# A change to a kernel

A Trainium2 kernel in raw Bass. Each change is traced through the code before it is run; then its result is given, and at the end why.

## The inputs

From the reference program:

~~~python
kernel_name = 'mk_seq_preln_d4_jaxref_r8_30f0a4'
~~~

The reference program's inputs, by name, type and shape:

~~~text
L0_attn_x: float32 [16, 256, 128]
L0_attn_gamma: float32 [128]
L0_attn_w_q: float32 [128, 1024]
L0_attn_w_kv: float32 [128, 2048]
L0_attn_null_kv: float32 [16, 4, 64]
L0_attn_q_scale: float32 [64]
L0_attn_k_scale: float32 [64]
L0_attn_w_out: float32 [1024, 128]
L0_ffn_w1: float32 [128, 512]
L0_ffn_b1: float32 [512]
L0_ffn_w2: float32 [512, 128]
L0_ffn_b2: float32 [128]
L1_attn_Wc_down: float32 [128, 64]
L1_attn_Wq_up: float32 [64, 128]
L1_attn_Wkv_up: float32 [64, 16]
L1_attn_Wc_proj: float32 [128, 128]
L1_ffn_w1_w: float32 [512, 128]
L1_ffn_w1_s: float32 [512]
L1_ffn_w2_w: float32 [512, 128]
L1_ffn_w2_s: float32 [512]
L1_ffn_h1_w: float32 [512, 512]
L1_ffn_h1_s: float32 [512]
L1_ffn_h2_w: float32 [512, 512]
L1_ffn_h2_s: float32 [512]
L1_ffn_w3_w: float32 [128, 512]
L1_ffn_w3_s: float32 [128]
L2_attn_W_qkv: float32 [128, 3072]
L2_attn_b_qkv: float32 [3072]
L2_attn_W_out: float32 [1024, 128]
L2_attn_b_out: float32 [128]
L2_ffn_gate_w: float32 [8, 128]
L2_ffn_gate_b: float32 [8]
L2_ffn_w1: float32 [8, 512, 128]
L2_ffn_b1: float32 [8, 512]
L2_ffn_w2: float32 [8, 128, 512]
L2_ffn_b2: float32 [8, 128]
L3_attn_w_in: float32 [384, 128]
L3_attn_b_in: float32 [384]
L3_attn_w_out: float32 [128, 128]
L3_attn_b_out: float32 [128]
L3_ffn_W_r: float32 [128, 128]
L3_ffn_W_k: float32 [128, 128]
L3_ffn_W_v: float32 [128, 128]
L3_ffn_mu_r: float32 [128]
L3_ffn_mu_k: float32 [128]
~~~

## The kernel

This version passes the check below. Parts that the changes do not touch are left out, as marked.

~~~python
from contextlib import ExitStack
import numpy as np
import concourse.bass as bass
from concourse import mybir
ALU = mybir.AluOpType
ACT = mybir.ActivationFunctionType
F32 = mybir.dt.float32
F32R = mybir.dt.float32r
BF16 = mybir.dt.bfloat16
X = mybir.AxisListType.X
NSEQ = 16
NT = 2 * NSEQ
NEG = -1e30
CA, CP, SPAC, OA, PA = (1, 0, 1), (1, 0, 1), 1, 1, 0
GAP = [2, 12, 30, 2]
AFF = (0, 0, 0, 0)
PZ, UZ, SZ, TU = {0: 12, 2: 8}, {0: 18, 2: 14}, {0: 16, 2: 16}, {0: 4, 2: 4}
L1 = 12
MS, MP = 3, 6
P8 = {1: 6, 3: 5}
P0_ = 18
EV = 4
PCOLS = {}
_at = 0
for _n, _w in [("gamma", 1), ("qs", 1), ("ks", 1), ("f_b1", 4), ("f_b2", 1), ("t_s1", 4), ("t_s2", 4),
               ("t_h1", 4), ("t_h2", 4), ("t_s3", 1), ("a2_bq", 8), ("a2_bk", 8), ("a2_bv", 8), ("a2_bo", 1),
               ("m_b1", 32), ("m_b2", 8), ("a3_bv", 1), ("a3_bo", 1), ("mu_r", 1), ("mu_k", 1), ("alibi", 16),
               ("nbias", 32), ("a3_bqk", 256), ("m_gb", 8), ("rev", 8), ("sl128", 16)]:
    PCOLS[_n] = (_at, _w)
    _at += _w
NPC = _at
class Tok:
    __slots__ = ("sem", "val", "used", "dma")
    def __init__(self, sem=None, dma=False):
        self.sem, self.val, self.used, self.dma = sem, 0, False, dma
class Queue:
    def __init__(self, sem):
        self.sem, self.items = sem, []
    def __call__(self, fn, *waits):
        tok = Tok(self.sem)
        self.items.append((fn, flat(waits), tok))
        return tok
    def dma(self, fn, sem, *waits):
        tok = Tok(sem, True)
        self.items.append((fn, flat(waits), tok))
        tok.val = 16
        return tok
    def count(self):
        n = 0
        for _, _, tok in self.items:
            if not tok.dma and tok.used:
                n += 1
                tok.val = n
    def emit(self, eng):
        seen = {}
        for fn, waits, tok in self.items:
            need = {}
            for w in waits:
                need[id(w.sem)] = max(need.get(id(w.sem), (0, None))[0], w.val), w.sem
            for k, (v, sem) in need.items():
                if seen.get(k, 0) < v:
                    eng.wait_ge(sem, v)
# ... lines 63 to 68 left out
def flat(ws):
    out = []
    for w in ws:
        if w is None:
            continue
        if isinstance(w, (list, tuple)):
            out += flat(w)
        else:
            w.used = True
            out.append(w)
    return out
class Buf:
    def __init__(self, ap):
        self.ap, self.free, self.held, self.stamp = ap, [], False, 0
    def done(self, *toks):
        assert self.held
        self.free, self.held = list(toks), False
        Ring.clock += 1
        self.stamp = Ring.clock
class Ring:
    clock = 0
    def __init__(self, aps, name=""):
        self.name = name
        self.bufs = [Buf(a) for a in aps]
    def take(self):
        b = min((b for b in self.bufs if not b.held), key=lambda b: b.stamp, default=None)
        assert b is not None, self.name
        b.held = True
        return b
def drive(gens, starts):
    todo, live, tick = list(zip(starts, gens)), [], 0
    while todo or live:
        while todo and todo[0][0] <= tick:
            live.append(todo.pop(0)[1])
        for g in list(live):
            try:
                next(g)
            except StopIteration:
                live.remove(g)
        tick += 1
def build(nc, t, out, layers=8):
    ctx = ExitStack()
    with ctx:
        def sb(name, shape, dt=F32):
            return ctx.enter_context(nc.sbuf_tensor(name, shape, dt))
        def sem(name):
            return ctx.enter_context(nc.semaphore(name))
        PE, AC, DV, PO, SP = (Queue(sem(f"s_{n}")) for n in ("pe", "act", "dve", "pool", "sp"))
        nsem, loads = [0], []
        def load(dst, src, *waits):
            nsem[0] += 1
            loads.append(SP.dma(lambda e: e.dma_start(dst, src), sem(f"d{nsem[0]}"), *waits))
            return loads[-1]
        XR = sb("XR", [128, NT, 128])
        wA = sb("wA", [128, 2, 4128], F32R)
        wB = sb("wB", [128, 2, 5632], F32R)
        wS = sb("wS", [128, 2, 1456], F32R)
        stg = Ring([sb(f"stg{i}", [128, 512])[:, :] for i in range(2)])
        par = sb("par", [128, NPC])
        ident = sb("ident", [128, 128])
# ... lines 129 to 143 left out
        FW = stage.enter_context(nc.sbuf_tensor("FW", [128, 10784], F32))
        psum = Ring([ctx.enter_context(nc.psum_tensor(f"ps{i}", [128, 512], F32)) for i in range(8)], "psum")
        def pc(name, i=0, w=1):
            return par[:, PCOLS[name][0] + i:PCOLS[name][0] + i + w]
        def copy(q, o, i, *w):
            return q(lambda e: e.tensor_copy(o, i), *w)
        def act(o, i, f, *w, bias=0.0, scale=1.0):
            return AC(lambda e: e.activation(o, i, f, bias=bias, scale=scale), *w)
        def tt(q, o, a, b, op, *w):
            return q(lambda e: e.tensor_tensor(o, a, b, op), *w)
        def ts(q, o, a, s1, op0, *w, s2=None, op1=ALU.bypass):
            return q(lambda e: e.tensor_scalar(o, a, s1, s2, op0, op1), *w)
        def stt(o, a, s, b, op0, op1, *w):
            return DV(lambda e: e.scalar_tensor_tensor(o, a, s, b, op0, op1), *w)
        def mm(o, l, r, *w, start=True, stop=True, skip=False):
            return PE(lambda e: e.matmul(o, l, r, start=start, stop=stop, skip_group_check=skip), *w)
        def mm3(o, L, R, *w, start=True, stop=True):
            mm(o, L[0], R[0], *w, start=start, stop=False)
            mm(o, L[1], R[0], start=False, stop=False)
            return mm(o, L[0], R[1], start=False, stop=stop)
        def tr(o, i, *w):
            return PE(lambda e: e.transpose(o, i, ident[0:i.shape[0], 0:i.shape[0]]), *w)
        def fv(a):
            return a.bitcast(F32)
        def split_sb(hi, lo, src, *w, q=None):
            a = copy(DV, hi, src, *w)
            b = tt(q or DV, lo, src, fv(hi), ALU.subtract, a)
            return [a, b]
        c_par = load(par[:, :], t["par"])
        c_id = load(ident[:, :], t["ident"])
        x_in = [load(XR[:, 0:8, :], t["x"][:, 0:8, :])]
        c_nh = PO(lambda e: e.memset(nhalf[:, :], -0.5))
        w0, w0_l = [], []
        for a in range(8):
            w0_l.append(load(FW[:, 4096 + 512 * a:4608 + 512 * a], t["a0_w"][:, 512 * a:512 * a + 512]))
        for a in range(8):
            c, src = slice(512 * a, 512 * a + 512), FW[:, 4096 + 512 * a:4608 + 512 * a]
            h_ = act(wA[:, 0, c], src, ACT.Copy, w0_l[a])
            w0 += [h_, tt(PO if a % 3 == 2 else DV, wA[:, 1, c], src, fv(wA[:, 0, c]), ALU.subtract, h_, w0_l[a])]
        c_idb = copy(DV, identb[:, :], ident[:, :], c_id)
        cv = []
        for dst, at, w, name in ((mk[:, :, :].rearrange("p a b -> p (a b)"), 640, 384, "mk"),
                                 (am[:, :, :].rearrange("p a b -> p (a b)"), 1024, 2048, "am"),
                                 (row127[:, :], 3072, 128, "row127")):
            l = load(FW[:, at:at + w], t[name])
            cv.append(copy(DV, dst, FW[:, at:at + w], l))
        c_mk, c_am, c_one = cv
        x_in += [load(XR[:, 8 * i:8 * i + 8, :], t["x"][:, 8 * i:8 * i + 8, :]) for i in range(1, 4)]
        c_sel0 = load(FW[:, 0:640], t["sel"])
        c_sel = copy(DV, sel[:, :, :].rearrange("p a b -> p (a b)"), FW[:, 0:640], c_sel0)
        x_tok = [[x_in[i // 8]] for i in range(NT)]
        marks = {"w": {}}
        def load_w(dst, o, src, *waits, rows=128):
            toks = []
            for _ in loader(toks, dst, o, src, *waits, rows=rows):
                pass
            return toks
        def loader(toks, dst, o, src, *waits, rows=128, dve=False, slow=False):
            n = src.shape[1]
            for a in range(0, n, 512):
                b = min(n, a + 512)
                s = stg.take()
                l = load(s.ap[0:rows, 0:b - a], src[:, a:b], waits, s.free)
                h = act(dst[0:rows, 0, o + a:o + b], s.ap[0:rows, 0:b - a], ACT.Copy, l, waits)
                d = (DV if dve and a % 1024 else PO)(lambda e, s=s, a=a, b=b: e.tensor_tensor(
                    dst[0:rows, 1, o + a:o + b], s.ap[0:rows, 0:b - a], fv(dst[0:rows, 0, o + a:o + b]),
                    ALU.subtract), h, l)
                s.done(h, d)
                toks += [h, d]
                if a % 1024 or slow:
                    yield
        def W(buf, o, w, rows=slice(0, 128)):
            return buf[rows, 0, o:o + w], buf[rows, 1, o:o + w]
        stat = Ring(stat_b)
        def norm_tile(z, x, *w):
            s = stat.take()
            a = s.ap
            t0 = DV(lambda e: e.bn_stats(a[:, 0:6], x), w, s.free)
            t1 = DV(lambda e: e.bn_aggr(a[:, 6:8], a[:, 0:6]), t0)
            t2 = ts(PO, a[:, 8:9], a[:, 7:8], 1e-5, ALU.add, t1)
            t3 = tt(PO, a[:, 9:10], a[:, 8:9], nhalf[:, 0:1], ALU.pow, t2, c_nh)
            yield
            t4 = ts(DV, z, x, a[:, 6:7], ALU.subtract, t3, t1, s2=a[:, 9:10], op1=ALU.mult)
            s.done(t4)
            return t4
        def both(*gens):
            res = [None] * len(gens)
            live = dict(enumerate(gens))
            while live:
                for k in list(live):
                    try:
                        next(live[k])
# ... lines 236 to 241 left out
        def carve(region, plan):
            at, rings = 0, {}
            for name, n, w in plan:
                rings[name] = Ring([region[:, at + i * w:at + (i + 1) * w] for i in range(n)], name)
                at += n * w
            assert at <= region.shape[1], (at, region.shape)
            return rings
        n = [0]
        def phase_rings(before, rplan, fplan):
            nonlocal stage
            stage.close()
            stage = ExitStack()
            n[0] += 1
            r = {}
            for name, plan, dt in (("R", rplan, F32R), ("F", fplan, F32)):
                w = sum(a * b for _, a, b in plan)
                r.update(carve(stage.enter_context(nc.sbuf_tensor(f"{name}{n[0]}", [128, w], dt)), plan))
            for ring in r.values():
                for b in ring.bufs:
                    b.free = list(before)
            return r
        def attention(kind, before, wt, extra=()):
            wide = kind in (0, 2)
            causal = kind != 2
            HD = 64 if wide else 8
            VC = HD + 1
            nblk = 3 if causal else 2
            escale = {0: 1.0, 1: 8 ** -0.5, 2: 0.125, 3: 8 ** -0.5}[kind]
            last = []
            if wide:
                rings = phase_rings(before,
                                    [("zT", 3, 512), ("qk", 3, 2048), ("OT", 3, 512), ("mT", 3, 256)],
                                    [("z", 4, 256), ("raw", 3, 1024), ("V", 4, 8 * VC), ("P", 3, 512), ("O", 6, 512)])
            else:
                rings = phase_rings(before,
                                    [("zT", 2, 512), ("OT", 2, 512), ("qa", 2, 1024), ("ka", 1, 256) if kind == 1 else
                                     ("ka", 2, 1024), ("kz", 3, 1024), ("V", 3, 228) if kind == 1 else ("V", 2, 720),
                                     ("hl", 5, 1024), ("qT", 2, 256), ("q2", 2, 256)] +
                                    ([("lt", 2, 512)] if kind == 1 else []),
                                    [("z", 3, 256), ("P", 3, 512), ("OTs", 2, 256), ("o9", 2, 72), ("O", 2, 256),
                                     ("raw", 1, 512)] + ([] if kind == 1 else [("Vr", 3, 256)]))
            R = rings
            R["small"] = small
            pn_init, v_init, qa_init, kz_init = [], [], [], []
            if wide:
                for b in R["V"].bufs:
                    v = b.ap.rearrange("p (a c) -> p a c", c=VC)
                    v_init.append(PO(lambda e, v=v: e.memset(v[:, :, HD:VC], 1.0), before))
            else:
                for name, toks in (("V", v_init), ("qa", qa_init), ("ka", qa_init), ("kz", kz_init)):
                    for b in R[name].bufs:
                        z_ = PO(lambda e, b=b: e.memset(fv(b.ap), 0.0), before)
                        cols = []
                        if name == "V":
                            w = b.ap.shape[1] // 2
                            for kt in range(2):
                                cols += [w * kt + 96 + 8] if kind == 1 else [w * kt + 114 * h + 8 for h in range(4)]
                            cols = [b.ap[:, c:c + 1] for c in cols]
                        elif name == "ka":
                            cols = [b.ap.rearrange("p (a c) -> p a c", c=32)[:, :, 24:25]]
                        for c in cols:
                            z_ = PO(lambda e, c=c: e.memset(fv(c), 1.0), z_)
                        toks.append(z_)
            seqs = [dict() for _ in range(NSEQ)]
            if kind == 0:
                pn_ring = Ring([stage.enter_context(nc.sbuf_tensor(f"pn{i}", [128, 2, 96], F32R)) for i in range(2)])
                pnT_ring = Ring([stage.enter_context(nc.sbuf_tensor(f"pnT{i}", [96, 256], F32R)) for i in range(2)])
                for b in pn_ring.bufs:
                    pn_init.append(PO(lambda e, b=b: e.memset(fv(b.ap[:, :, :]), 0.0), before))
            def prep(b):
                S = seqs[b]
# ... lines 313 to 326 left out
                z.done(p)
                zT = R["zT"].take()
                hi, lo = zT.ap[:, 0:256], zT.ap[:, 256:512]
                if kind == 0:
                    a = act(hi, ps.ap[:, 0:256], ACT.Identity, p, zT.free, c_par, scale=pc("gamma"))
                    d = stt(lo, ps.ap[:, 0:256], pc("gamma"), fv(hi), ALU.mult, ALU.subtract, a, p)
                else:
                    a = act(hi, ps.ap[:, 0:256], ACT.Copy, p, zT.free)
                    d = tt(DV, lo, ps.ap[:, 0:256], fv(hi), ALU.subtract, a, p)
                ps.done(a, d)
                S.update(zT=zT, hi=hi, lo=lo, z=[a, d], users=[])
                yield
                if kind == 0:
# ... lines 340 to 344 left out
                    S["sn"] = sn
                    S["sn_t"] = act(sn.ap, ps.ap[:, 0:64], ACT.Copy, p, sn.free)
                    ps.done(S["sn_t"])
                    S["users"].append(p)
# ... lines 349 to 352 left out
            def prep8(b, S):
                hi, lo = S["hi"], S["lo"]
                zt = S["z"]
                if kind == 1:
# ... lines 357 to 359 left out
                    hi, lo = lt.ap[:, 0:256], lt.ap[:, 256:512]
                    a = act(hi, ps.ap[:, 0:256], ACT.Copy, p, lt.free)
                    d = tt(DV, lo, ps.ap[:, 0:256], fv(hi), ALU.subtract, a, p)
                    ps.done(a, d)
                    S["users"].append(p)
                    zt = [a, d]
                    yield
                ps, raw = psum.take(), R["raw"].take()
                if kind == 1:
                    V = R["V"].take()
                    for i in range(2):
                        L = (hi[:, 128 * i:128 * i + 128], lo[:, 128 * i:128 * i + 128])
                        p = mm3(ps.ap[:, 144 * i:144 * i + 144], L, W(wS, 1152, 144), zt, wt, ps.free)
                    lt.done(p)
                    src = ps.ap[:, 0:288].rearrange("p (t c) -> p t c", t=2)
                    a = act(raw.ap[:, 0:288].rearrange("p (t c) -> p t c", t=2), src, ACT.Copy, p, raw.free)
                    v = V.ap.rearrange("p (t c) -> p t c", t=2)[:, :, 96:114]
                    vh = act(v[:, :, 0:8], src[:, :, 136:144], ACT.Copy, p, V.free, v_init)
                    vt = [vh, tt(DV, v[:, :, 9:17], src[:, :, 136:144], fv(v[:, :, 0:8]), ALU.subtract, vh, p)]
                    ps.done(a, vt)
                    rq = raw.ap[:, 0:288].rearrange("p (t c) -> p t c", t=2)[:, :, 0:128]
                    rk = raw.ap[:, 0:288].rearrange("p (t c) -> p t c", t=2)[:, :, 128:136]
                    S["Vat"] = lambda kt, h: V.ap[:, 114 * kt + 96 - 32 * h:114 * kt + 114]
                    S["V"], S["V_t"] = V, vt
                    S["zT"].done(S["users"])
                    rt = [a]
                else:
                    for i in range(2):
                        L = (hi[:, 128 * i:128 * i + 128], lo[:, 128 * i:128 * i + 128])
                        p = mm3(ps.ap[:, 256 * i:256 * i + 256], L, W(wS, 0, 256), zt, wt, ps.free)
                    bq = pc("a3_bqk", 0, 256)
                    src = ps.ap.__getitem__((slice(None), slice(0, 512)))
                    a = []
                    for i in range(2):
# ... lines 394 to 403 left out
                def parts(src, dst, cols, *w):
                    c0 = cols[0][0]
                    toks = []
                    for ti in range(2):
                        h1 = copy(DV, dst[:, ti, :, c0:c0 + 8], src[:, ti], *w)
                        toks.append(h1)
                        for c in cols[0][1:]:
                            toks.append(copy(PO if PA else DV, dst[:, ti, :, c:c + 8], src[:, ti], *w))
                        toks.append(tt(DV, dst[:, ti, :, cols[1]:cols[1] + 8], src[:, ti],
                                       fv(dst[:, ti, :, c0:c0 + 8]), ALU.subtract, h1, *w))
                    return toks
# ... lines 415 to 425 left out
                else:
# ... lines 427 to 432 left out
                    for i in range(2):
                        L = (hi[:, 128 * i:128 * i + 128], lo[:, 128 * i:128 * i + 128])
                        p = mm3(ps.ap[:, 128 * i:128 * i + 128], L, W(wS, 256, 128), zt, wt, ps.free)
                    S["users"].append(p)
                    V = R["Vr"].take()
# ... lines 438 to 441 left out
            def turn_k(k, stride, at, *w):
                ps, kz = psum.take(), R["kz"].take()
                for i in range(2):
                    p = tr(ps.ap[:, 128 * i:128 * i + 128], fv(k[:, stride * i + at:stride * i + at + 128]), w, c_id,
                           ps.free)
                toks = []
                for h in range(4):
                    r = slice(32 * h, 32 * h + 32)
                    o, i_ = kz.ap[r, 256 * h:256 * h + 256], ps.ap[r, 0:256]
                    toks.append(act(o, i_, ACT.Copy, p, kz.free, kz_init))
                ps.done(toks)
                return kz, toks, p
            def unit8(b, u):
                S = seqs[b]
# ... lines 456 to 473 left out
                for n in range(3):
# ... lines 475 to 493 left out
                    nt.append(d)
                qT.done(p)
                yield
                ps = psum.take()
                for i in range(2):
                    p = tr(ps.ap[:, 128 * i:128 * i + 128], fv(qcols[i]), nt, c_id, ps.free)
                q2 = R["q2"].take()
                q2_t = act(q2.ap, ps.ap[:, 0:256], ACT.Copy, p, q2.free)
                ps.done(q2_t)
                if last_u:
# ... lines 504 to 506 left out
                for n in range(3):
# ... lines 508 to 526 left out
                    H_, P_ = g.ap[:, 0:512], Pb.ap
                    e = act(P_, ps.ap[:, :], ACT.Exp, p, Pb.free, scale=escale)
                    ps.done(e)
                    a = act(H_, P_, ACT.Copy, e, g.free) if CA[n] else copy(DV, H_, P_, e, g.free)
                    d = tt(PO if CP[n] else DV, g.ap[:, 512:1024], P_, fv(H_), ALU.subtract, a, e, g.free)
                    Pb.done(a, d)
                    hl.append((g, a, d))
                if kind == 3:
                    V = R["V"].take()
                    src = S["V"].ap.rearrange("p (t h c) -> p t h c", t=2, c=8)[:, :, 4 * u:4 * u + 4]
                    vh, vl = [], []
                    for kt in range(2):
                        hi, lo = (bass.AP(V.ap.tensor, V.ap.offset + 360 * kt + o, [V.ap.ap[0], [114, 4], [1, 8]])
                                  for o in (0, 9))
                        vh.append(copy(DV, hi, src[:, kt], S["Vr_t"], V.free, v_init))
                        vl.append(tt(DV, lo, src[:, kt], fv(hi), ALU.subtract, vh[-1], V.free))
                    V_t, Vat = vh + vl, lambda kt, h: V.ap[:, 360 * kt + 82 * h:360 * kt + 114 * h + 18]
                else:
                    V_t, Vat = S["V_t"], S["Vat"]
                q2.done(st)
                if kind == 3:
# ... lines 548 to 552 left out
                for part in range(2):
                    for kt in range(2):
                        for h in (3, 2, 1, 0):
                            g = hl[2 if kt else h // 2]
                            c = 512 * part + (128 * h if kt else 256 * (h % 2))
                            p = mm(pv.ap[0:32 * h + 18, 128 * kt:256], Vat(kt, h),
                                   g[0].ap[:, c:c + 256 - 128 * kt], g[1 + part], V_t, pv.free,
                                   start=(part == 0 and kt == 0 and h == 3), stop=True, skip=True)
                for g in hl:
                    g[0].done(p)
                if kind == 3:
                    V.done(p)
                if last_u:
                    S["V"].done(p if kind == 1 else V_t)
                Ts = R["OTs"].take()
                a = act(Ts.ap[0:114, :], pv.ap[0:114, 0:256], ACT.Copy, p, Ts.free)
                pv.done(a)
                yield
                ps = psum.take()
                for i in range(2):
                    p = tr(ps.ap[:, 128 * i:128 * i + 114], Ts.ap[0:114, 128 * i:128 * i + 128], a, c_id, ps.free)
                Ts.done(p)
                rs, o9 = rbuf.take(), R["o9"].take()
                g = ps.ap[:, 0:256].rearrange("p (a c) -> p a c", c=32)
                o = o9.ap.rearrange("p (a c) -> p a c", c=9)
                a0 = act(o, g[:, :, 9:18], ACT.Copy, p, o9.free) if OA else copy(DV, o, g[:, :, 9:18], p, o9.free)
                a = tt(DV, o, g[:, :, 0:9], o, ALU.add, a0, p)
                ps.done(a)
                r = rs.ap[:, :, :].rearrange("p t h -> p (t h)")
                d = DV(lambda e: e.reciprocal(r, o[:, :, 8]), a, rs.free)
                if not S["O"]:
                    S["O"].append(R["O"].take())
                O = S["O"][-1].ap.rearrange("p (t c) -> p t c", t=2)[:, :, 32 * u:32 * u + 32]
                d = tt(DV, O.rearrange("p t (h c) -> p t h c", c=8), o9.ap.rearrange("p (t h c) -> p t h c", t=2, c=9)[:, :, :, 0:8],
                       rs.ap[:, :, :].unsqueeze(3).to_broadcast([128, 2, 4, 8]), ALU.mult, d, S["O"][-1].free)
                rs.done(d)
                o9.done(d)
                S["O_t"].append(d)
            def unit(b, u):
                S = seqs[b]
                U = {}
                if wide:
                    zh, zl = S["hi"], S["lo"]
                    tok3 = lambda ps, o, *w: [mm3(ps.ap[:, 256 * i:256 * i + 256],
                                                  (zh[:, 128 * i:128 * i + 128], zl[:, 128 * i:128 * i + 128]),
                                                  W(wA, o, 256), S["z"], wt, *w) for i in range(2)][-1]
                    if kind == 0:
                        ss = R["small"].take()
                        raws, rd = [], []
                        for n, o in ((0, 0), (1, 1024)):
                            ps = psum.take()
                            p = tok3(ps, o + 256 * u, ps.free)
                            raw = R["raw"].take()
                            s0 = act(raw.ap[:, 0:512], ps.ap[:, :], ACT.Square, p, raw.free)
                            s1 = act(raw.ap[:, 512:1024], ps.ap[:, :], ACT.Copy, p)
                            ps.done(s0, s1)
                            d = DV(lambda e, raw=raw, n=n: e.tensor_reduce(
                                ss.ap[:, 8 * n:8 * n + 8], raw.ap[:, 0:512].rearrange("p (a c) -> p a c", c=64), X, ALU.add),
                                s0, ss.free)
                            raws.append((raw, s1))
                            rd.append(d)
                            yield
                        m = ts(PO, ss.ap[:, 16:32], ss.ap[:, 0:16], 1e-24, ALU.max, rd)
                        m = tt(PO, ss.ap[:, 32:48], ss.ap[:, 16:32], nhalf[:, 0:16], ALU.pow, m, c_nh)
                        ns = []
                        for n in range(2):
                            raw, s1 = raws[n]
                            r = ss.ap[:, 32 + 8 * n:40 + 8 * n].unsqueeze(2).to_broadcast([128, 8, 64])
                            ns.append(tt(PO, raw.ap[:, 0:512].rearrange("p (a c) -> p a c", c=64),
                                         raw.ap[:, 512:1024].rearrange("p (a c) -> p a c", c=64), r, ALU.mult, m, s1, rd[n]))
                        yield
                        V = R["V"].take()
                        v4 = V.ap.rearrange("p (t h c) -> p t h c", t=2, c=VC)
                        ps = psum.take()
                        p = tok3(ps, 2048 + 256 * u, ps.free)
                        S["users"].append(p)
                        vt = act(v4[:, :, :, 0:64], ps.ap[:, :].rearrange("p (t h c) -> p t h c", t=2, c=64), ACT.Copy, p,
                                 V.free, v_init)
                        ps.done(vt)
                        yield
                        qk = R["qk"].take()
                        qh, ql, kh, kl = (qk.ap[:, 512 * i:512 * i + 512] for i in range(4))
                        qk_t = []
                        for n, (h, l, s) in enumerate(((qh, ql, None), (kh, kl, None))):
                            raw = raws[n][0]
                            ps = psum.take()
                            for pr in range(2):
                                for i in range(2):
                                    p = tr(ps.ap[:, 256 * pr + 128 * i:256 * pr + 128 * i + 128],
                                           raw.ap[:, 256 * i + 128 * pr:256 * i + 128 * pr + 128], ns[n], c_id, ps.free)
                            raw.done(p)
                            sc = qs8[:, 0:1] if n == 0 else pc("ks")
                            a = act(h, ps.ap[:, :], ACT.Identity, p, qk.free, c_qs8, c_par, scale=sc)
                            d = stt(l, ps.ap[:, :], sc, fv(h), ALU.mult, ALU.subtract, a, p, qk.free)
                            ps.done(a, d)
                            qk_t += [a, d]
                            yield
                    else:
                        qk = R["qk"].take()
                        qh, ql, kh, kl = (qk.ap[:, 512 * i:512 * i + 512] for i in range(4))
                        qk_t = []
                        for n, (h, l, o, bn) in enumerate(((qh, ql, 0, "a2_bq"), (kh, kl, 1024, "a2_bk"))):
                            ps = psum.take()
                            for pr in range(2):
                                p = mm3(ps.ap[:, 256 * pr:256 * pr + 256], W(wA, o + 256 * u + 128 * pr, 128), (zh, zl),
                                        S["z"], wt, ps.free)
                            cs = [slice(256 * pr, 256 * pr + 256) for pr in range(2)]
                            a = [act(h[:, c], ps.ap[:, c], ACT.Identity, p, qk.free, c_par, bias=pc(bn, 2 * u + pr))
                                 for pr, c in enumerate(cs)]
                            d = [stt(l[:, c], ps.ap[:, c], pc(bn, 2 * u + pr), fv(h[:, c]), ALU.add, ALU.subtract, a, p)
                                 for pr, c in enumerate(cs)]
                            qk_t += a + d
                            ps.done(a, d)
                            yield
                        V = R["V"].take()
                        v4 = V.ap.rearrange("p (t h c) -> p t h c", t=2, c=VC)
                        ps = psum.take()
                        p = tok3(ps, 2048 + 256 * u, ps.free)
                        S["users"].append(p)
                        vt = act(v4[:, :, :, 0:64], ps.ap[:, :].rearrange("p (t h c) -> p t h c", t=2, c=64), ACT.Copy, p,
                                 V.free, v_init)
                        ps.done(vt)
                        yield
                    if u == 3:
                        S["zT"].done(S["users"])
                    V_t = [vt]
                    Vat = lambda kt, h: V.ap[:, VC * (4 * kt + h):VC * (4 * kt + h) + VC]
                    qv = lambda T, h: T[64 * (h % 2):64 * (h % 2) + 64, 256 * (h // 2):256 * (h // 2) + 256]
                    smax = lambda h: (qv(qh, h), qv(kh, h))
                    passes = lambda h: [(qv(kh, h), qv(qh, h)), (qv(kl, h), qv(qh, h)), (qv(kh, h), qv(ql, h))]
                else:
                    qk_t = S["qk_t"]
                    V_t = S["V_t"]
                    Vat = lambda kt, h: S["Vat"](kt, 4 * u + h)
                    qT, kT = S["qT"].ap, S["kT"].ap
                    kv = (lambda h: kT[32 * h:32 * h + 32, 0:256]) if kind == 1 else \
                        (lambda h: kT[32 * h:32 * h + 32, 256 * u:256 * u + 256])
                    qv = lambda h: qT[32 * h:32 * h + 32, 256 * u:256 * u + 256]
                    smax = lambda h: (qv(h), kv(h))
                    passes = lambda h: [(kv(h), qv(h))]
                sm = R["small"].take()
                mx = sm.ap[:, 0:4 * nblk].rearrange("p (h k) -> p h k", h=4)
                mtoks = []
                for h in range(4):
                    ps = psum.take()
                    q_, k_ = smax(h)
                    if causal:
                        g = ps.ap[:, 0:384]
                        mm(ps.ap[:, 0:128], q_[:, 0:128], k_[:, 0:128], qk_t, ps.free, start=True, stop=True, skip=True)
                        mm(ps.ap[:, 128:384], q_[:, 128:256], k_, start=False, stop=True, skip=True)
                        gd = ps.ap[:, :].rearrange("p (a c) -> p a c", c=256)[:, :, 0:128]
                        if kind == 0:
                            mm(ps.ap[:, 128:256], row127[:, :], am[:, 4 * u + h, :], c_one, c_am, start=False, stop=True,
                               skip=True)
                            D = am[:, 4 * u + h, :].unsqueeze(1).to_broadcast([128, 2, 128])
                            p = mm(gd, identb[:, :], D, c_idb, c_am, start=False, stop=True, skip=True)
                        else:
                            if kind == 3:
                                mm(ps.ap[:, 128:256], identb[:, :], mk[:, 1, :], c_idb, c_mk, start=False, stop=True,
                                   skip=True)
                            D = mk[:, 0, :].unsqueeze(1).to_broadcast([128, 2, 128])
                            p = mm(gd, identb[:, :], D, c_idb, c_mk, start=False, stop=True, skip=True)
                    else:
                        g = ps.ap[:, 0:512]
                        for qt in range(2):
                            p = mm(ps.ap[:, 256 * qt:256 * qt + 256], q_[:, 128 * qt:128 * qt + 128], k_, qk_t, ps.free)
                    d = DV(lambda e, g=g, h=h: e.tensor_reduce(
                        mx[:, h, :], g.rearrange("p (k c) -> p k c", k=nblk), X, ALU.max, negate=True), p, sm.free)
# ... lines 721 to 728 left out
                if causal:
                    if kind == 0:
                        s128 = pc("sl128", 4 * u, 4)
                        d = tt(DV, sm.ap[:, 12:16], mx[:, :, 2], s128, ALU.subtract, mtoks, c_par)
                        d = tt(DV, sm.ap[:, 20:24], sm.ap[:, 12:16], mx[:, :, 1], ALU.min, d)
                        d0 = copy(DV, sm.ap[:, 16:20], mx[:, :, 0], mtoks)
                        rq = ss.ap[:, 32:40].rearrange("p (t h) -> p t h", t=2).unsqueeze(3)
                        snr = S["sn"].ap.rearrange("p (t h n) -> p t h n", t=2, n=2)[:, :, 4 * u:4 * u + 4, :]
                        sn = sm.ap[:, 24:40].rearrange("p (t h n) -> p t h n", t=2, n=2)
                        nt = []
                        for i in range(2):
                            nt.append(tt(DV, sn[:, i], snr[:, i], rq[:, i].to_broadcast([128, 4, 2]), ALU.mult,
                                         S["sn_t"], m))
                        n2 = []
                        for i in range(2):
                            n2.append(tt(DV, sm.ap[:, 24 + 8 * i:32 + 8 * i], sm.ap[:, 24 + 8 * i:32 + 8 * i],
                                         pc("nbias", 8 * u, 8), ALU.add, nt))
                        ss.done(nt)
                        S["users0"] = S.get("users0", []) + nt
# ... lines 748 to 754 left out
                        nt_ = [d]
                        n5 = [tt(DV, sn[:, i], sn[:, i], fv(nr[:, i]).unsqueeze(2).to_broadcast([128, 4, 2]), ALU.add, d)
                              for i in range(2)]
                        n6 = act(sm.ap[:, 48:64], sm.ap[:, 24:40], ACT.Exp, n5)
                        pn = pn_ring.take()
                        s6 = sm.ap[:, 48:64].rearrange("p (t a) -> p t a", t=2)
                        a1 = copy(DV, pn.ap[:, :, 0:8], s6, n6, pn.free, pn_init)
                        a2 = copy(DV, pn.ap[:, :, 64:72], s6, n6)
                        a3 = tt(DV, pn.ap[:, :, 32:40], s6, fv(pn.ap[:, :, 0:8]), ALU.subtract, a1)
                        pn_t = [a1, a2, a3]
                        sm_last = [a1, a2, a3]
                else:
                    nt_ = [copy(DV, n4[:, :, 64 * r:64 * r + 4], mx.rearrange("p h t -> p t h"), mtoks, nm.free, c_nm)
                           for r in range(2)]
                    sm_last = nt_
# ... lines 770 to 779 left out
                else:
                    nm.done(p)
                mT = R["mT"].take()
                mt_t = [copy(DV, mT.ap, ps.ap[:, 0:256], p, mT.free)]
                if kind == 0:
                    pnT = pnT_ring.take()
                    pnt_t = copy(DV, pnT.ap[:, :], ps.ap[0:96, 256:512], p, pnT.free)
                    ps.done(mt_t, pnt_t)
                else:
                    ps.done(mt_t)
                yield
                pv = None
                pend = None
                stlast = []
                for h in range(5):
                    if h < 4:
                        ps = psum.take()
                        pl = passes(h)
                        c0 = ps.ap[:, 0:256]
                        qs1 = slice(128, 256) if causal else slice(0, 256)
                        c1 = ps.ap[:, 256:384] if causal else ps.ap[:, 256:512]
                        for n, (k_, q_) in enumerate(pl):
# ... lines 802 to 818 left out
                        P_ = R["P"].take()
# ... lines 820 to 871 left out
                OW = 4 * HD if wide else 128
                oc = 0 if wide else 4 * HD * u
                for qt in range(2):
                    g = pv[qt].ap[:, 0:4 * VC].rearrange("p (h c) -> p h c", c=VC)
                    a = DV(lambda e, g=g, qt=qt: e.reciprocal(rs.ap[:, qt, :], g[:, :, HD]), p, rs.free)
                    O = Ob.ap[:, 0:2 * OW].rearrange("p (t c) -> p t c", t=2)[:, qt, oc:oc + 4 * HD]
# ... lines 878 to 883 left out
            def final(b):
                S = seqs[b]
# ... lines 886 to 889 left out
                for j in range(npair + 1):
                    if j < npair:
                        ps = psum.take()
                        Ob = S["O"][j // 2]
                        O = Ob.ap[:, 0:(512 if wide else 256)].rearrange("p (t c) -> p t c", t=2)
# ... lines 895 to 897 left out
                        OT = R["OT"].take()
# ... lines 899 to 931 left out
            if not wide:
                SP_ = SPAC
# ... lines 934 to 951 left out
        c_qs8 = ts(DV, qs8[:, :], pc("qs"), 8.0, ALU.mult, c_par)
# ... lines 953 to 957 left out
        nvs = wB[0:96, :, 2048:3088]
        def ff_rings(kind, before):
            return phase_rings(before, [("zT", 3, 1024), ("hr", 5, 2048)],
                               [("z", 2, 512), ("hf", 6, 512), ("y", 3, 512), ("ac", 2, 512)] +
                               ([("zp", 2, 1028)] if kind == 3 else []))
        def ff_prep(R, g):
            z = R["z"].take()
            zz = z.ap.rearrange("p (t f) -> p t f", t=4)
            res = yield from both(*[norm_tile(zz[:, i, :], XR[:, 4 * g + i, :], x_tok[4 * g + i], z.free)
                                    for i in range(4)])
            yield
            ps = psum.take()
            for i in range(4):
                p = tr(ps.ap[:, 128 * i:128 * i + 128], zz[:, i, :], res[i], c_id, ps.free)
            z.done(p)
            return ps, p
        def ff_z(R, g):
            ps, p = yield from ff_prep(R, g)
            zT = R["zT"].take()
            hi, lo = zT.ap[:, 0:512], zT.ap[:, 512:1024]
            a = act(hi, ps.ap[:, :], ACT.Copy, p, zT.free)
            d = tt(DV, lo, ps.ap[:, :], fv(hi), ALU.subtract, a, p)
            ps.done(a, d)
            yield
            return zT, (hi, lo), [a, d]
        def ff_out(R, g, y, yt, last, store=False):
            ps = psum.take()
            for i in range(4):
                p = tr(ps.ap[:, 128 * i:128 * i + 128], y.ap[:, 128 * i:128 * i + 128], yt, c_id, ps.free)
            y.done(p)
            xs = XR[:, 4 * g:4 * g + 4, :].rearrange("p t c -> p (t c)")
            d = tt(DV, xs, ps.ap[:, :], xs, ALU.add, p, [x_tok[4 * g + i] for i in range(4)])
            ps.done(d)
            for i in range(4):
                x_tok[4 * g + i] = [d]
            last.append(d)
        def ffn(kind, before, wt, extra=()):
            last = []
            R = ff_rings(kind, before)
            HR = R["hr"]
            def hidden(L, R_, K, fn):
# ... lines 999 to 1016 left out
                return hs
            def hsrc(hs):
                return lambda k: ((hs[k // 2][1][:, 0, k % 2], hs[k // 2][1][:, 1, k % 2]), hs[k // 2][2][k % 2])
            def f0(g):
                zT, z, zt = yield from ff_z(R, g)
                def gelu(j, ps, p, f):
                    e = act(f.ap, ps.ap[:, :], ACT.Gelu, p, f.free, c_par, bias=pc("f_b1", j))
                    ps.done(e)
                    pr.append(p)
                    return e
# ... lines 1027 to 1074 left out
                    def gelu(j, ps, p, f, sn=sn):
                        e = act(f.ap, ps.ap[:, :], ACT.Gelu, p, f.free, c_par, scale=pc(sn, j))
                        ps.done(e)
                        pl.append(p)
                        return e
# ... lines 1080 to 1154 left out
            def f2(g):
                E = moe
# ... lines 1157 to 1163 left out
                G = gs.ap
# ... lines 1165 to 1185 left out
                S = moe_s[g] = {"acc": R["ac"].take(), "prev": None, "pl": []}
                S["h"] = (zT, z, zt, gT, gt_t)
            def f2e(g, e_):
                if True:
                    S = moe_s[g]
                    zT, z, zt, gT, gt_t = S["h"]
                    acc = S["acc"]
                    E = moe
# ... lines 1194 to 1203 left out
                    def relu(j, ps, p, f, e_=e_):
                        e = act(f.ap, ps.ap[:, :], ACT.Relu, p, f.free, c_par, bias=pc("m_b1", 4 * e_ + j))
                        ps.done(e)
                        pl.append(p)
                        return e
# ... lines 1209 to 1254 left out
        ps = psum.take()
# ... lines 1256 to 1267 left out
        ps = psum.take()
# ... lines 1269 to 1272 left out
        h_ = copy(DV, wA[:, 0, 4096:4128], ps.ap[:, 0:32], p)
# ... lines 1274 to 1334 left out
def lay_out(i):
# ... lines 1336 to 1400 left out
    blk = np.zeros((128, 128), f)
# ... lines 1402 to 1419 left out
    T = np.ascontiguousarray
# ... lines 1421 to 1428 left out
def kernel(**inputs):
# ... lines 1430 to 1433 left out
    for name, a in lay_out(inputs).items():
        arrays[f"in_{name}"] = a
        args[name] = nc.dram_tensor(f"in_{name}", a.shape, mybir.dt.from_np(a.dtype), kind="ExternalInput").ap()
    out = nc.dram_tensor("out_0", (128, NT, 128), F32, kind="ExternalOutput").ap()
# ... lines 1438 to 1442 left out
~~~

## The check

Each version is built for the chip and then run in the instruction-level simulator with its race detector on. The run must end, and the outputs must be finite and agree with the reference within bounds. A version can fail by a data race, a semaphore race, a deadlock, NaN or inf, wrong values, a read of memory that it has not written, or a refusal by the build. The simulator fills memory that was never written with NaN and refuses most reads of bytes that still belong to an earlier tile. The race detector takes semaphore waits and drains, with what follows from them, as order. Queue order serves between TensorE's matmuls and transposes, except in the row-tile case below; on another engine it does not order a compute instruction's write after an earlier compute instruction's read, whatever the distance. It also counts as data races, when nothing orders them, two engines on one PSUM bank and 32-partition quadrant, reads included; two matmuls from different row tiles of one tiling mode into one bank and quadrant; and two Pool instructions in which different Q7 cores both read or both write the same 16 partitions, the cores being counted from each operand's start partition. A wait on an engine's compute instruction covers its earlier compute instructions. Most reads of SBUF or PSUM bytes last written under another tensor's name are refused, padding included.

## Change 1, to the kernel above

~~~diff
--- before.py
+++ after.py
@@ -16,6 +16,8 @@
 AFF = (0, 0, 0, 0)
 PZ, UZ, SZ, TU = {0: 12, 2: 8}, {0: 18, 2: 14}, {0: 16, 2: 16}, {0: 4, 2: 4}
 L1 = 12
+ZTN, OTN, CQ, YS = 2, 2, 0, 0
+ZN = 4
 MS, MP = 3, 6
 P8 = {1: 6, 3: 5}
 P0_ = 18
@@ -270,8 +272,8 @@
             last = []
             if wide:
                 rings = phase_rings(before,
-                                    [("zT", 3, 512), ("qk", 3, 2048), ("OT", 3, 512), ("mT", 3, 256)],
-                                    [("z", 4, 256), ("raw", 3, 1024), ("V", 4, 8 * VC), ("P", 3, 512), ("O", 6, 512)])
+                                    [("zT", ZTN, 512), ("qk", 3, 2560), ("OT", OTN, 512), ("mT", 2, 256)],
+                                    [("z", ZN, 256), ("raw", 3, 1024), ("V", 4, 8 * VC), ("P", 3, 512), ("O", 6, 512)])
             else:
                 rings = phase_rings(before,
                                     [("zT", 2, 512), ("OT", 2, 512), ("qa", 2, 1024), ("ka", 1, 256) if kind == 1 else
@@ -588,6 +590,31 @@
                 rs.done(d)
                 o9.done(d)
                 S["O_t"].append(d)
+            def stack(n, T, ql, ps, par_, npar, p, *w):
+                P = ps.ap[:, :].rearrange("p (r c) -> p r c", r=2)
+                T4 = T.rearrange("p (r a c) -> p r a c", r=2, a=2)
+                L = ql.rearrange("p (r c) -> p r c", r=2)
+                toks = []
+                for a in range(2):
+                    here, there = slice(64 * a, 64 * a + 64), slice(64 - 64 * a, 128 - 64 * a)
+                    for r in range(npar):
+                        c = slice(0, 2) if npar == 1 else slice(r, r + 1)
+                        v = par_(r)[here]
+                        src = P[here, c]
+                        if npar == 1:
+                            h_ = act(T4[here, c, a], src, ACT.Identity, p, w, scale=v)
+                        else:
+                            h_ = act(T4[here, c, a], src, ACT.Identity, p, w, bias=v)
+                        o = L[here, c] if n == 0 else T4[there, c, a]
+                        l_ = stt(o, src, v, fv(T4[here, c, a]), ALU.mult if npar == 1 else ALU.add, ALU.subtract, h_, p, w)
+                        toks += [h_, l_]
+                    if n == 0:
+                        q = AC if CQ == 1 else PO if CQ == 2 else DV
+                        if CQ == 1:
+                            toks.append(act(T4[there, :, a], fv(T4[here, :, a]), ACT.Copy, toks))
+                        else:
+                            toks.append(copy(q, T4[there, :, a], fv(T4[here, :, a]), toks))
+                return toks
             def unit(b, u):
                 S = seqs[b]
                 U = {}
@@ -631,9 +658,9 @@
                         ps.done(vt)
                         yield
                         qk = R["qk"].take()
-                        qh, ql, kh, kl = (qk.ap[:, 512 * i:512 * i + 512] for i in range(4))
+                        q1, k1, ql = qk.ap[:, 0:1024], qk.ap[:, 1024:2048], qk.ap[:, 2048:2560]
                         qk_t = []
-                        for n, (h, l, s) in enumerate(((qh, ql, None), (kh, kl, None))):
+                        for n in range(2):
                             raw = raws[n][0]
                             ps = psum.take()
                             for pr in range(2):
@@ -642,27 +669,22 @@
                                            raw.ap[:, 256 * i + 128 * pr:256 * i + 128 * pr + 128], ns[n], c_id, ps.free)
                             raw.done(p)
                             sc = qs8[:, 0:1] if n == 0 else pc("ks")
-                            a = act(h, ps.ap[:, :], ACT.Identity, p, qk.free, c_qs8, c_par, scale=sc)
-                            d = stt(l, ps.ap[:, :], sc, fv(h), ALU.mult, ALU.subtract, a, p, qk.free)
-                            ps.done(a, d)
-                            qk_t += [a, d]
+                            toks = stack(n, (q1, k1)[n], ql, ps, lambda r: sc, 1, p, qk.free, c_qs8, c_par)
+                            ps.done(toks)
+                            qk_t += toks
                             yield
                     else:
                         qk = R["qk"].take()
-                        qh, ql, kh, kl = (qk.ap[:, 512 * i:512 * i + 512] for i in range(4))
+                        q1, k1, ql = qk.ap[:, 0:1024], qk.ap[:, 1024:2048], qk.ap[:, 2048:2560]
                         qk_t = []
-                        for n, (h, l, o, bn) in enumerate(((qh, ql, 0, "a2_bq"), (kh, kl, 1024, "a2_bk"))):
+                        for n, (o, bn) in enumerate(((0, "a2_bq"), (1024, "a2_bk"))):
                             ps = psum.take()
                             for pr in range(2):
                                 p = mm3(ps.ap[:, 256 * pr:256 * pr + 256], W(wA, o + 256 * u + 128 * pr, 128), (zh, zl),
                                         S["z"], wt, ps.free)
-                            cs = [slice(256 * pr, 256 * pr + 256) for pr in range(2)]
-                            a = [act(h[:, c], ps.ap[:, c], ACT.Identity, p, qk.free, c_par, bias=pc(bn, 2 * u + pr))
-                                 for pr, c in enumerate(cs)]
-                            d = [stt(l[:, c], ps.ap[:, c], pc(bn, 2 * u + pr), fv(h[:, c]), ALU.add, ALU.subtract, a, p)
-                                 for pr, c in enumerate(cs)]
-                            qk_t += a + d
-                            ps.done(a, d)
+                            toks = stack(n, (q1, k1)[n], ql, ps, lambda r: pc(bn, 2 * u + r), 2, p, qk.free, c_par)
+                            ps.done(toks)
+                            qk_t += toks
                             yield
                         V = R["V"].take()
                         v4 = V.ap.rearrange("p (t h c) -> p t h c", t=2, c=VC)
@@ -677,19 +699,13 @@
                         S["zT"].done(S["users"])
                     V_t = [vt]
                     Vat = lambda kt, h: V.ap[:, VC * (4 * kt + h):VC * (4 * kt + h) + VC]
-                    qv = lambda T, h: T[64 * (h % 2):64 * (h % 2) + 64, 256 * (h // 2):256 * (h // 2) + 256]
-                    smax = lambda h: (qv(qh, h), qv(kh, h))
-                    passes = lambda h: [(qv(kh, h), qv(qh, h)), (qv(kl, h), qv(qh, h)), (qv(kh, h), qv(ql, h))]
-                else:
-                    qk_t = S["qk_t"]
-                    V_t = S["V_t"]
-                    Vat = lambda kt, h: S["Vat"](kt, 4 * u + h)
-                    qT, kT = S["qT"].ap, S["kT"].ap
-                    kv = (lambda h: kT[32 * h:32 * h + 32, 0:256]) if kind == 1 else \
-                        (lambda h: kT[32 * h:32 * h + 32, 256 * u:256 * u + 256])
-                    qv = lambda h: qT[32 * h:32 * h + 32, 256 * u:256 * u + 256]
-                    smax = lambda h: (qv(h), kv(h))
-                    passes = lambda h: [(kv(h), qv(h))]
+                    nat = lambda h: slice(64 * (h % 2), 64 * (h % 2) + 64)
+                    blk = lambda T, h, r: T[r, 256 * h:256 * h + 256]
+                    smax = lambda h: (blk(q1, h, nat(h)), blk(k1, h, nat(h)))
+                    passes = lambda h: [(blk(k1, h, slice(0, 128)), blk(q1, h, slice(0, 128))),
+                                        (blk(k1, h, nat(h)), ql[nat(h), 256 * (h // 2):256 * (h // 2) + 256])]
+                for _ in range(YS):
+                    yield
                 sm = R["small"].take()
                 mx = sm.ap[:, 0:4 * nblk].rearrange("p (h k) -> p h k", h=4)
                 mtoks = []
~~~

### Trace

**Step 1. The hunks.**
1. Constants: `ZTN, OTN, CQ, YS = 2, 2, 0, 0` and `ZN = 4`.
2. Wide ring plan: zT 3→2, OT 3→2, mT 3→2, qk width 2048→2560, z still 4.
3. New `stack`: writes the q or k halves of a qk buffer from one PSUM tile, with ACT, DVE and DVE copies.
4. Kind 0 in `unit`: qk split into q1 (0:1024), k1 (1024:2048), ql (2048:2560); `stack(..., npar=1)`.
5. Kind 2 in `unit`: same split; `stack(..., npar=2)` with biases `pc(bn, 2*u+r)`.
6. Score operands: `smax` on 64 natural rows, `passes` now two entries (128 rows, then 64). The non-wide branch is removed, and a zero-trip `YS` loop is added.

**Step 2. Space.** The R plan was 1536+6144+1536+768 = 9984 words and is now 1024+7680+1024+512 = 10240 words, so growth is 1024 bytes. F is 1024+3072+2080+1536+3072 = 10784 words. The kind 0 phase also holds pn (2×192) and pnT (2×256), 896 words, giving 21920 words = 87680 bytes. The `ff_rings` plan for kind 3 needs 3072+10240 plus 1024+3072+1536+1024+2056, which is 22024 words = 88096 bytes, on the same stage. The wide phase stays below that one, which the passing version already holds.

**Step 3. Fewer buffers.** Could `take` find nothing free, or could the shorter rings deadlock? `take` picks a buffer that is not held, and its `free` tokens come from `done`, so they belong to instructions already queued. A wait therefore always points backward in build order, and no cycle can arise. Whether three buffers are ever held at once depends on the start ticks passed to `drive`, and on `prep` and `final`, which are partly left out. No printed line shows the `assert` firing. This stays a small open risk.

**Step 4. Layout of `stack`.** `T4` splits 1024 columns as r, a, c, so block 2r+a starts at column 256(2r+a), matching `blk(T, h, r)` with h = 2r+a. For h = 1 (r=0, a=1), here = 64:128, and `T4[here, ., 1]` takes columns 256:512 from ps rows 64:128, columns 0:256. The old `qv` read rows 64:128, columns 0:256 for h = 1, so the head mapping agrees. For h = 3, ps columns 256:512 and rows 64:128 agree too.

**Step 5. Values.** For n=0, the natural rows hold qh, the other rows receive a copy of qh, and ql holds the low part. For n=1, the natural rows hold kh and the other rows kl. The 128-row pass gives kh·qh + kl·qh. The second pass takes kh on `nat(h)` and `ql[nat(h), 256*(h//2)...]`, giving kh·ql. The sum of the three old passes is reproduced. All 128 rows of all four blocks are written before use: here and there, a = 0 and 1, r = 0 and 1. ql is written for both halves. All tokens enter `qk_t`. The lines that issue `passes` (802 to 818) are left out; the operand widths remain 256 columns.

**Step 6. Operand rules.** For n=1, `stt` reads PSUM rows here, SBUF rows here and a scalar `v` at rows here, and writes rows there. It has one PSUM tensor input and one SBUF tensor input, so two SBUF tensors never start in different quadrants. Start partitions are 0 and 64, spanning 64 partitions. The DVE copy has one SBUF input and writes F32R. These forms close without a fault.

**Step 7. TensorE row tiles.** Pass one uses rows 0:128, pass two rows 0:64 or 64:128 of the same score bank. Is that the forbidden pair? The rule concerns different row tiles of one tiling mode. Here one matmul is full height and the other a 64-row tile, and within one head's bank only one 64-row tile, `nat(h)`, occurs. That is not the pair the check names.

**Step 8. Kind 0 PSUM reads.** With npar=1, range(npar) has one trip.
- a=0: `h_` on ACT reads ps rows 0:64, then `l_` on DVE waits for `h_`.
- a=1: ACT reads ps rows 64:128, waiting only for p and w.

`l_` of a=0 may still run, but it reads quadrants 0 and 1 while ACT reads quadrants 2 and 3. The Trainium skill's PSUM page says different quadrants of a bank can be accessed together. The suspicion closes for kind 0.

**Step 9. Kind 2 PSUM reads.** With npar=2 and a=0, here = 0:64:
- r=0, ACT: `act(T4[here, c, a], src, ACT.Identity, p, w, bias=v)` reads ps rows 0:64, columns 0:256.
- r=0, DVE: `stt(o, src, v, ..., h_, p, w)` waits for that ACT value, then reads the same PSUM region.
- r=1, ACT: `h_` reads ps rows 0:64, columns 256:512, waiting for `p, w` only.
- r=1, DVE: waits for the second `h_`.

ps is `[128, 512]` F32, 2048 bytes per partition, one bank. Columns 0:256 and 256:512 therefore lie in one bank, and both instructions touch quadrants 0 and 1. Is there an order between the DVE read at r=0 and the ACT read at r=1?

**Step 10. Testing the order.** If the first `h_` sets s_act to N, the second sets N+1, since both tokens are used. DVE's `l_` for r=0 waits for N. It can start as soon as the first ACT instruction completes, exactly when the second may run. The second ACT instruction's waits are p on PE, `qk.free` and `c_par`, all older than the DVE instruction. There is no yield inside `stack`, so nothing queued on ACT between them waits on DVE. `emit` appends only waits listed in `waits`; lines 63 to 68 are left out, but the printed wait loop uses the item's own waits. The ACT instruction is thus not after `l_`, and `l_` is not after it.

The removed code built both ACT instructions into list `a` first, and each `stt` waited on all of `a`, covering the second ACT read. That wait went with the removed block. The same gap recurs at a=1 on quadrants 2 and 3, and for n=1.

**Step 11. Consequence.** ScalarE and VectorE on one bank and quadrant collide even when both read and the columns are disjoint, as the Trainium skill's PSUM page states. The check counts the unordered pair as a data race whatever the timing.

**Step 12. SBUF side of `stack`.** The n=0 copy for a=0 waits for the a=0 tokens and writes rows 64:128 of blocks 0 and 2. Later a=1 instructions write blocks 1 and 3 and ql rows 64:128, all disjoint. `ps.done(toks)` and `qk_t += toks` cover every reader and writer. Nothing further appears here.

**Step 13. Removed branch.** `unit` now defines `smax` and `passes` only when wide. The non-wide kinds have `unit8`; their driver lines 934 to 951 are left out, so no fault is shown.

**Step 14. Weighing.** The ring assertion is possible but unshown. The missing order between the r=0 DVE read and the r=1 ACT read of one bank and quadrant follows from printed lines and holds on every schedule once attention kind 2 runs. The forecast is a data race on a PSUM bank.

Verdict before the run: it fails with a data race (chance of passing: 5 in 100).

### Result

The version failed with a data race.

~~~text
PsumBankConflict: PSUM bank conflict (core 0): DVE READ(ps5) and the earlier Activation READ(ps5) both use PSUM bank 5, partitions 0-31, and nothing orders them: the earlier instruction is Activation instruction #2008 and engine DVE is only synchronized with Activation instructions through #2007.
Prior Instruction I-4355 : ACT Activation out=[dt.float32r@R5_set+1536:[[10240, 64], [1, 256]]] in=[dt.float32@ps5_set+256:[[512, 64], [1, 256]], dt.float32@par_set+26:[[430, 64], [1, 1]], 1, 0] func=ActivationFunctionType.Identity  update:S[s_act]++1
Current Instruction I-16190 : DVE TensorScalarPtr wait:S[s_pe]>=2541 out=[dt.float32r@R5_set+3072:[[10240, 64], [1, 256]]] in=[dt.float32@ps5_set:[[512, 64], [1, 256]], dt.float32@par_set+25:[[430, 64], [1, 1]], dt.float32@R5_set+1024:[[10240, 64], [1, 256]]] op0=AluOpType.add reverse0=False op1=AluOpType.subtract reverse1=False apply_transpose=False is_tensor_scalar_addr=False is_scalar_tensor_tensor=True is_tensor_tensor_scan=False negate_second_output=False  update:S[s_dve]++1
~~~

## Trying a fix

Step 9, with step 10's missing order. Activation #2008 is the r=1 `h_` (`par_set+26`); the DVE instruction is the r=0 `l_` (`par_set+25`, writing `ql` at 3072), synchronized only through #2007. Each `l_` must wait for all `h_` of its rows, as the removed list did.

~~~diff
--- before.py
+++ after.py
@@ -598,4 +598,5 @@
                 for a in range(2):
                     here, there = slice(64 * a, 64 * a + 64), slice(64 - 64 * a, 128 - 64 * a)
+                    hs = []
                     for r in range(npar):
                         c = slice(0, 2) if npar == 1 else slice(r, r + 1)
@@ -606,7 +607,13 @@
                         else:
                             h_ = act(T4[here, c, a], src, ACT.Identity, p, w, bias=v)
+                        hs.append(h_)
+                    toks += hs
+                    for r in range(npar):
+                        c = slice(0, 2) if npar == 1 else slice(r, r + 1)
+                        v = par_(r)[here]
+                        src = P[here, c]
                         o = L[here, c] if n == 0 else T4[there, c, a]
-                        l_ = stt(o, src, v, fv(T4[here, c, a]), ALU.mult if npar == 1 else ALU.add, ALU.subtract, h_, p, w)
-                        toks += [h_, l_]
+                        l_ = stt(o, src, v, fv(T4[here, c, a]), ALU.mult if npar == 1 else ALU.add, ALU.subtract, hs, p, w)
+                        toks.append(l_)
                     if n == 0:
                         q = AC if CQ == 1 else PO if CQ == 2 else DV
~~~

Both ScalarE reads of one row half now precede both VectorE reads, for either `a` and either `n`. Reads of the other half lie in other quadrants. Values, ring sizes and the tokens handed to `ps.done` stay the same, and every wait still points to an earlier item, so no deadlock is added. The ring assertion did not fire in the build. What remains is a fault later in kind 2 that the first one hid. Chance of passing: 88 in 100.

The patched version passed the check.

The run confirms the missing order and shows no second fault; the patched version was not run on a chip. The patch cures the race. It gives up the overlap of an r=0 `l_` with the r=1 `h_`, which was itself the collision. "Each `l_` must wait" is too strong: making the r=1 `act` wait on the r=0 `l_` would also order them. The `a=1` and `n=1` instances were not tested apart.

## Why change 1 failed

The deciding rule is in the check and on the Trainium skill's PSUM page: unordered accesses of two engines to one bank and quadrant can collide, reads included, at disjoint columns too. Before the change, every `stt` of kind 2's q and k halves waited on the whole list `a`, hence on both ACT reads. The page's measurements on trn2 give `PSUM_COLLISION` and mostly wrong read data, so results are at risk where the reads overlap in time.

The trace in hindsight. Steps 9 to 11 decided it, and they hold: step 9 named the pair, step 10 found no wait either way, and step 11 gave the rule. The first run reported one instance, n=0 and a=0; the recurrences at a=1 and n=1 follow from the same lines. The first run's build had already settled step 3's open risk, the assertion; the passing run of the patched version, which keeps the shorter rings, bears out that they do not deadlock. It also agrees with step 7 on the row tiles and step 8 on kind 0, whose order the patch leaves as it was.

To carry over. When a change interleaves two engines' accesses to one PSUM tile piece by piece, check that each access is ordered, either way round, against every access of the other engine to that bank and quadrant, reads included, not only the one whose result it uses; disjoint columns do not help.
